# A change to a kernel

A Trainium2 kernel in raw Bass. Each change is traced through the code before it is run; then its result is given, and at the end why.

## The inputs

From the reference program:

~~~python
kernel_name = 'mk_rec_standalone_d1_rec_r8_a6f00c'
_drawn_inputs = setup_inputs
def setup_inputs(seed: int=0):
    np.random.seed(seed)
    _w = jnp.asarray
    def _rec_inputs():
        import jax
        import jax.numpy as jnp
        _rk = jax.random.key(seed)
        r_sequence_ids = jax.random.randint(jax.random.fold_in(_rk, 1), (1024, 200), 35, 109962, jnp.int32)
        return r_sequence_ids
    r_sequence_ids = _rec_inputs()
    def _L0_rec_setup():
        import jax, jax.numpy as jnp
        import numpy as np
        N_ITEMS = 12500
        HIDDEN = 512
        BATCH = 64
        SEQ = 200
        key = jax.random.key(seed)
        k1, k2, k3 = jax.random.split(key, 3)
        sequence_ids = jax.random.randint(k1, (BATCH, SEQ), 0, 13750, dtype=jnp.int64 if jax.config.jax_enable_x64 else jnp.int32)
        emb_table = jax.random.normal(k2, (N_ITEMS, HIDDEN), dtype=jnp.float32) * 0.02
        proj_w = jax.random.normal(k3, (HIDDEN, N_ITEMS), dtype=jnp.float32) * 0.02
        proj_b = jnp.zeros((N_ITEMS,), dtype=jnp.float32)
        return {'sequence_ids': sequence_ids, 'emb_table': emb_table, 'proj_w': proj_w, 'proj_b': proj_b}
    _L0_rec_all = _L0_rec_setup()
    _L0_rec_in = {k: v for k, v in _L0_rec_all.items() if k in ('emb_table', 'proj_w', 'proj_b')}
    del _L0_rec_all
    return {'r_sequence_ids': r_sequence_ids, 'L0_rec_emb_table': _L0_rec_in['emb_table'], 'L0_rec_proj_w': _L0_rec_in['proj_w'], 'L0_rec_proj_b': _L0_rec_in['proj_b']}
def setup_inputs(seed=0):
    import zlib
    import numpy as np
    out = dict(_drawn_inputs(seed))
    spreads = {'L0_rec_proj_b': (0.0, 0.1)}
    factors = {'L0_rec_emb_table': 2.918, 'L0_rec_proj_w': 2.914}
    for name, (base, spread) in spreads.items():
        noise = np.random.default_rng([zlib.crc32(name.encode()), seed]).standard_normal(out[name].shape)
        drawn = base * np.exp(spread * noise) if base else spread * noise
        out[name] = jnp.asarray(drawn.astype(out[name].dtype))
    for name, factor in factors.items():
        out[name] = (out[name] * factor).astype(out[name].dtype)
    return out
~~~

## The kernel

This version passes the check below. Parts that the changes do not touch are left out, as marked.

~~~python
import concourse.bass as bass
from concourse import mybir
from contextlib import ExitStack
def mean_embedding_projection(nc, ids, table, proj, bias, out, FAST=26,
                              JOIN=(0, 10, 14, 17, 20, 22, 24, 26)):
    F32, F32R, BF16 = mybir.dt.float32, mybir.dt.float32r, mybir.dt.bfloat16
    I32, U32 = mybir.dt.int32, mybir.dt.uint32
    ALU, ACT, AX = mybir.AluOpType, mybir.ActivationFunctionType, mybir.AxisListType
    P = 128
    USERS, SEQ = ids.shape
    ITEMS, HID = table.shape
    TILES = USERS // P
    K = HID // P
    TOP = 8
    BW = 500
    NB = ITEMS // BW
    BACK = 1
    TURNS = TOP // BACK
    ROUNDS = 5
    SORTED = ROUNDS * TOP
    REST = SORTED - FAST
    REST_AT = 18
    LISTED = -(-FAST // TOP) * TOP
    RAW, SPLIT, BIAS, ROWS, PLACED, BANKS = 2, 5, 4, 12, 2, 6
    CH = 2
    ON_PE, DIAGS = 1, 4
    EARLY_TILES = 4
    PART_AT = (0, 32, 64)
    BIAS_ROWS = PART_AT[-1] + NB
    COLS = FAST * TILES
    GROUP, STAGE = 2, 6
    AGAIN = LISTED - FAST
    MORE = -(-(SEQ - FAST) // TOP)
    KEY_OPS = 4
    SORT_OPS = KEY_OPS + 2 * ROUNDS
    SORT_FIRST, SORT_AHEAD = 4, 2
    SORT_NEXT, SELECT_NEXT = (3, 7, 11, 15, 19), 23
    TURN_AHEAD, MEAN_AHEAD, REST_AHEAD, SUM_AHEAD = 1, 3, 3, 3
    RAW_AT, PARTS_AT = 2, 3
    VALUES, PLACE, TOTALS, BEFORE = P, P + REST, 2 * P, 2 * P + 2 * TILES
# ... lines 41 to 44 left out
    LOADS = start[-1] + NB
# ... lines 46 to 52 left out
    units = [(q, first + m) for q, first, n in steps for m in range(n)]
    UNITS = len(units)
# ... lines 55 to 57 left out
    joined = [min(r for r, (_, x) in enumerate(units) if x == t) for t in range(TILES)]
# ... lines 59 to 63 left out
    EARLY = joined[EARLY_TILES]
    assert all(not r < EARLY < r + n for r, _, _, n in stores)
    late = sorted({q for q, _ in units[EARLY:]})
    late_first = [min(r for r, (x, _) in enumerate(units) if x == q and r >= EARLY) for q in late]
    late_last = [max(r for r, (x, _) in enumerate(units) if x == q) for q in late]
    def column_due(c):
        t, j = divmod(c, FAST)
        begin, end = joined[t - 1] - MEAN_AHEAD + 1 if t > 1 else 0, joined[t] - SUM_AHEAD
        return begin + (end - begin) * j // (FAST - 1)
    split_due = [None] * SPLIT + [min(last_unit[q - SPLIT] + 1, first_unit[q] - 1) for q in range(SPLIT, LOADS)]
    w_view = proj.rearrange("(k p) n -> p k n", p=P)
    out_view = out.rearrange("(m p) n -> p m n", p=P)
# ... lines 76 to 78 left out
    with ctx:
        def sb(name, shape, dt):
            return ctx.enter_context(nc.sbuf_tensor(name, shape, dt))
        def sem(name):
            return ctx.enter_context(nc.semaphore(name))
# ... lines 84 to 87 left out
        index = sb("index", [P, TILES, SORTED], U32)
# ... lines 89 to 101 left out
        before = sb("before", [P, TILES], F32)
# ... lines 103 to 109 left out
        mask = sb("mask", [P, TILES, FAST], F32)
        diag = sb("diag", [P, DIAGS, P], F32)
        pick = sb("pick", [BIAS_ROWS, NB], BF16)
        placed = sb("placed", [P, PLACED, P], F32)
# ... lines 114 to 117 left out
        rest_rows = sb("rest_rows", [P, HID], F32)
        rest_mean = sb("rest_mean", [P, HID], F32)
        rows = sb("rows", [P, ROWS, HID], F32)
        mean = sb("mean", [P, HID], F32)
        ident = sb("ident", [P, P], F32)
        mean_hi = sb("mean_hi", [P, TILES, K * P], F32R)
        mean_lo = sb("mean_lo", [P, TILES, K * P], F32R)
        fb_key = sb("fb_key", [P, SEQ + AGAIN], F32)
        fb_top = sb("fb_top", [P, TOP], F32)
        fb_index = sb("fb_index", [P, TOP], U32)
        fb_rows = sb("fb_rows", [P, BACK, HID], F32)
        w_raw = sb("w_raw", [P, RAW, K, BW], F32)
        w_hi = sb("w_hi", [P, SPLIT, K, BW], F32R)
        w_lo = sb("w_lo", [P, SPLIT, K, BW], F32R)
        bias_sb = sb("bias_sb", [P, BIAS, BW], F32)
        stage = sb("stage", [P, STAGE, GROUP, BW], F32)
        slot_row = diag[:, 0].bitcast(I32)
        start_area = stage[:].rearrange("p g m n -> p (g m n)")
        valid = start_area[:, 0:TILES * SEQ].rearrange("p (t s) -> p t s", t=TILES)
        over = start_area[:, TILES * SEQ:TILES * (SEQ + MORE)].rearrange("p (t r) -> p t r", t=TILES)
        bias_raw = bias_sb[0:BIAS_ROWS, RAW_AT]
        bias_parts = bias_sb[0:BIAS_ROWS, PARTS_AT].bitcast(BF16)[:, 0:BW]
        acc = ctx.enter_context(nc.psum_tensor("acc", [P, BANKS, 512], F32))
        turned = ctx.enter_context(nc.psum_tensor("turned", [P, K * P], F32))
        sums = ctx.enter_context(nc.psum_tensor("sums", [P, HID], F32))
# ... lines 143 to 158 left out
        s_rest = sem("rests_summed")
# ... lines 160 to 165 left out
        s_added = sem("columns_added_by_tensor")
        s_summed = sem("columns_summed")
        s_cleared = sem("sums_cleared")
        s_mean = sem("means_ready")
# ... lines 170 to 174 left out
        s_fb_rows = sem("branch_rows_gathered")
        s_pool_passed = sem("pool_passed")
        s_dve_passed = sem("dve_passed")
        s_raw = [sem(f"w_loaded{i}") for i in range(RAW)]
        s_bias = [sem(f"bias_loaded{i}") for i in range(BIAS)]
        s_w_hi = sem("w_hi_ready")
        s_w_lo = sem("w_lo_ready")
# ... lines 182 to 185 left out
        s_diag = sem("diagonals_ready")
# ... lines 187 to 192 left out
        block = ctx.enter_context(nc.Block())
        def further(engine, t):
            return engine.value_load(need[0:1, t + TILES:t + TILES + 1], min_val=0, max_val=MORE)
        def further_before(engine, t):
            return engine.value_load(need[0:1, t:t + 1], min_val=0, max_val=MORE * TILES)
        def wait_moved(engine, n):
            if n <= EARLY:
                engine.wait_ge(s_moved_early, n)
            else:
                engine.wait_ge(s_moved, n - EARLY)
        def wait_used(engine, n):
            if n <= FAST * ON_PE:
                engine.wait_ge(s_added, n)
            else:
                engine.wait_ge(s_summed, n - FAST * ON_PE)
        @block.sync
        def _(sp):
            def load_w(q):
                if q >= RAW:
                    sp.wait_ge(s_w_lo, q - RAW + 1)
                sp.dma_start(w_raw[:, q % RAW], w_view[:, :, bass.ts(q % NB, BW)]).then_inc(s_raw[q % RAW], 16)
            def load_bias(i):
                if i == PARTS_AT:
                    sp.wait_ge(s_product, EARLY)
                elif i >= BIAS:
                    sp.wait_ge(s_moved, late_last[i - BIAS] + 1 - EARLY)
                sp.dma_start(bias_sb[:, i % BIAS], bias_view[late[i] % NB:late[i] % NB + 1].to_broadcast([P, BW])).then_inc(
                    s_bias[i % BIAS], 16)
            def store(g):
                r, q, first, n = stores[g]
                wait_moved(sp, r + n)
                sp.dma_start(out_view[:, first:first + n, bass.ts(q % NB, BW)],
                             stage[:, g % STAGE, 0:n]).then_inc(s_stored[g % STAGE], 16)
            sp.dma_start(ids_sb[:, 0], ids_view[:, 0]).then_inc(s_ids0, 16)
            sp.dma_start(ids_sb[:, 1:], ids_view[:, 1:]).then_inc(s_ids, 16)
            for q in range(RAW):
                load_w(q)
            sp.wait_ge(s_bias_zero, 1)
            for at in PART_AT:
                sp.dma_start(bias_raw[at:at + NB], bias_view).then_inc(s_bias_raw, 16)
            for q in range(RAW, SPLIT + RAW):
                load_w(q)
            sp.wait_ge(s_bias_parts, 3)
            for r in range(UNITS):
                for g in range(len(stores)):
                    if stores[g][0] + stores[g][3] - 1 == r:
                        store(g)
                for q in range(SPLIT + RAW, LOADS):
                    if split_due[q - RAW] == r:
                        load_w(q)
                for i in range(len(late)):
                    if r == (joined[EARLY_TILES - 1] if i < PARTS_AT else EARLY if i == PARTS_AT else late_last[i - BIAS]):
                        load_bias(i)
            for i in range(STAGE):
                sp.wait_ge(s_stored[i], 16 * len(range(i, len(stores), STAGE)))
        @block.gpsimd
        def _(pool):
            def alone():
                pool.sem_inc(s_pool_passed, 1)
            pool.memset(ident[:], 0.0).then_inc(s_ident, 1)
            pool.wait_ge(s_ident, 1)
            pool.affine_select(out=ident[:], in_=ident[:], compare_op=ALU.not_equal, fill=1.0, base=0,
                               pattern=[[-1, P]], channel_multiplier=1).then_inc(s_ident, 1)
            pool.iota(limit[:], pattern=[[TOP, MORE]], base=FAST, channel_multiplier=0).then_inc(s_ident, 1)
            pool.iota(slot_row, pattern=[[1, P]], base=0, channel_multiplier=0).then_inc(s_ident, 1)
            pool.iota(slot_col[:], pattern=[[1, 1]], base=0, channel_multiplier=1).then_inc(s_ident, 1)
            pool.memset(ones_b[:], 1.0).then_inc(s_ident, 1)
            pool.wait_ge(s_ident, 6)
            pool.affine_select(out=earlier[:], in_=ones_b[:], compare_op=ALU.is_ge, fill=0.0, base=-1,
                               pattern=[[1, P]], channel_multiplier=-1).then_inc(s_ident, 1)
            def gather(dst, column):
                return pool.indirect_dma_start(
                    out=dst, out_offset=None, in_=table,
                    in_offset=bass.IndirectOffsetOnAxis(ap=column, axis=0),
                    bounds_check=ITEMS - 1, oob_is_err=False)
            for t in range(TILES):
                for j in range(FAST):
                    c = FAST * t + j
                    if j == REST_AT:
                        pool.wait_ge(s_rest_index, t + 1)
                        if t:
                            pool.wait_ge(s_rest, t)
                        else:
                            pool.wait_ge(s_rest_zeroed, 1)
                        alone()
                        gather(rest_rows[:], rest_index[:, t:t + 1]).then_inc(s_rest_rows, 16)
                    if j % TOP == 0:
                        pool.wait_ge(s_index, ROUNDS * t + j // TOP + 1)
                    if c % CH == 0:
                        if c < ROWS:
                            pool.wait_ge(s_zeroed, c // CH + 1)
                        else:
                            wait_used(pool, c - ROWS + CH)
                        alone()
                    elif j % TOP == 0:
                        alone()
                    gather(rows[:, c % ROWS], index[:, t, j:j + 1]).then_inc(s_rows[c % ROWS], 16)
                pool.wait_ge(s_need, 1)
                rounds = further(pool, t)
                with pool.If(rounds > 0):
                    rounds_before = further_before(pool, t)
                    with pool.Fori(0, rounds) as r:
                        for turn in range(TURNS):
                            pool.wait_ge(s_fb_go, TURNS * (rounds_before + r) + (turn + 1))
                            alone()
                            for c in range(BACK):
                                gather(fb_rows[:, c], fb_index[:, BACK * turn + c:BACK * turn + c + 1]).then_inc(
                                    s_fb_rows, 16)
        @block.scalar
        def _(act):
            def clear(g):
                nc.scalar.activation(rows[:, CH * g:CH * (g + 1)].rearrange("p c d -> p (c d)"),
                                     zero[:, 0:1].to_broadcast([P, CH * HID]), ACT.Copy).then_inc(s_zeroed, 1)
            def diagonal(c):
                if c >= DIAGS:
                    act.wait_ge(s_added, c - DIAGS + 1)
                t, j = divmod(c, FAST)
                nc.scalar.activation(diag[:, c % DIAGS], ident[:], ACT.Copy, scale=mask[:, t, j:j + 1]).then_inc(s_diag, 1)
            def move_out(r):
                g = max(x for x in range(len(stores)) if stores[x][0] <= r)
                if r == stores[g][0] and g >= STAGE:
                    act.wait_ge(s_stored[g % STAGE], 16 * (g // STAGE))
                act.wait_ge(s_product, r + 1)
                nc.scalar.activation(stage[:, g % STAGE, r - stores[g][0]], acc[:, r % BANKS, 0:BW],
                                     ACT.Copy).then_inc(s_moved_early, 1)
            def w_high(q):
                if q >= SPLIT:
                    act.wait_ge(s_product, last_unit[q - SPLIT] + 1)
                act.wait_ge(s_raw[q % RAW], 16 * (q // RAW + 1))
                nc.scalar.activation(w_hi[:, q % SPLIT], w_raw[:, q % RAW], ACT.Copy).then_inc(s_w_hi, 1)
            def mean_high(t):
                act.wait_ge(s_turned, t + 1)
                nc.scalar.activation(mean_hi[:, t], turned[:], ACT.Copy).then_inc(s_mean_hi, 1)
            def place(t):
                act.wait_ge(s_rest_index, t + 1)
                nc.scalar.activation(placed[:, t % PLACED], turned[:, 0:P], ACT.Copy).then_inc(s_placed, 1)
            def rest_share(t):
                if t < ON_PE:
                    act.wait_ge(s_added, FAST * (t + 1))
                else:
                    act.wait_ge(s_rest, t + 1)
                nc.scalar.activation(rest_mean[:], turned[:], ACT.Copy,
                                     scale=inv_count[:, t:t + 1]).then_inc(s_rest_mean, 1)
            act.wait_ge(s_const, 1)
            for g in range(ROWS // CH):
                clear(g)
            nc.scalar.activation(rest_rows[:], zero[:, 0:1].to_broadcast([P, HID]), ACT.Copy).then_inc(s_rest_zeroed, 1)
            w_high(0)
            w_high(1)
            act.wait_ge(s_bias_raw, 16 * len(PART_AT))
            nc.scalar.activation(bias_parts, bias_raw, ACT.Copy).then_inc(s_bias_hi, 1)
            act.wait_ge(s_masks, 2)
            for c in range(DIAGS):
                diagonal(c)
            place(0)
            for c in range(DIAGS, FAST):
                diagonal(c)
                if c in (14, 18, 22):
                    w_high(2 + (c - 14) // 4)
            rest_share(0)
            mean_high(0)
            for r in range(UNITS):
                if r in joined[:-1]:
                    place(joined.index(r) + 1)
                if r + TURN_AHEAD in joined[1:]:
                    mean_high(joined.index(r + TURN_AHEAD))
                if r + REST_AHEAD in joined[1:]:
                    rest_share(joined.index(r + REST_AHEAD))
                for q in range(SPLIT, LOADS):
                    if split_due[q] == r:
                        w_high(q)
# ... lines 364 to 366 left out
        def _(dve):
            def alone():
                dve.sem_inc(s_dve_passed, 1)
            def keys(dst, t, step, at):
                dve.tensor_scalar(shift[:], ids_sb[:, t], 0.0, float(ITEMS), ALU.is_lt, ALU.mult).then_inc(step, 1)
                dve.wait_ge(step, at + 1)
                dve.tensor_tensor(dst, shift[:], ids_sb[:, t], ALU.add).then_inc(step, 1)
                dve.wait_ge(step, at + 2)
                dve.tensor_scalar(dst, dst, 0.0, -1.0, ALU.max, ALU.mult).then_inc(step, 1)
                dve.wait_ge(step, at + 3)
                dve.tensor_scalar(dst, dst, float(ITEMS), 0.0, ALU.add, ALU.max).then_inc(step, 1)
                dve.wait_ge(step, at + 4)
            def sort(t, r):
                at = SORT_OPS * t
                if r == 0:
                    keys(key[:], t, s_sort, at)
                eight = top[:, t, TOP * r:TOP * (r + 1)]
                dve.max(eight, key[:]).then_inc(s_sort, 1)
                dve.wait_ge(s_sort, at + KEY_OPS + 2 * r + 1)
                dve.tensor_scalar(index[:, t, TOP * r:TOP * (r + 1)], eight, -1.0, float(ITEMS),
                                  ALU.mult, ALU.add).then_inc(s_index, 1)
                dve.match_replace(key[:], eight, key[:], -1.0).then_inc(s_sort, 1)
                dve.wait_ge(s_sort, at + KEY_OPS + 2 * r + 2)
            def add_further(t):
                rounds = further(dve, t)
                with dve.If(rounds > 0):
                    rounds_before = further_before(dve, t)
                    keys(fb_key[:, 0:SEQ], t, s_fb[t], 0)
                    at = KEY_OPS
                    for r in range(LISTED // TOP):
                        dve.max(fb_top[:], fb_key[:, 0:SEQ]).then_inc(s_fb[t], 1)
                        dve.wait_ge(s_fb[t], at + 2 * r + 1)
                        dve.match_replace(fb_key[:, 0:SEQ], fb_top[:], fb_key[:, 0:SEQ], -1.0).then_inc(s_fb[t], 1)
                        dve.wait_ge(s_fb[t], at + 2 * r + 2)
                    at += 2 * (LISTED // TOP) + 1
                    dve.tensor_copy(fb_key[:, SEQ:], fb_top[:, TOP - AGAIN:]).then_inc(s_fb[t], 1)
                    dve.wait_ge(s_fb[t], at)
                    per_round = TOP + 2
                    with dve.Fori(0, rounds) as r:
                        step = per_round * r + at
                        dve.max(fb_top[:], fb_key[:]).then_inc(s_fb[t], 1)
                        dve.wait_ge(s_fb[t], step + 1)
                        alone()
                        dve.match_replace(fb_key[:], fb_top[:], fb_key[:], -1.0).then_inc(s_fb[t], 1)
                        dve.tensor_scalar(fb_index[:], fb_top[:], -1.0, float(ITEMS), ALU.mult, ALU.add)
                        for turn in range(TURNS):
                            dve.memset(fb_rows[:], 0.0).then_inc(s_fb_go, 1)
                            done = TURNS * (rounds_before + r) + (turn + 1)
                            dve.wait_ge(s_fb_rows, 16 * BACK * done)
                            for c in range(BACK):
                                dve.tensor_tensor(sums[:], sums[:], fb_rows[:, c], ALU.add).then_inc(s_fb[t], 1)
                                dve.wait_ge(s_fb[t], step + (2 + BACK * turn + c + 1))
                            alone()
            def add_column(c):
                t, j = divmod(c, FAST)
                dve.wait_ge(s_rows[c % ROWS], 16 * (c // ROWS + 1))
                if j == 0:
                    dve.wait_ge(s_mean, t)
                    dve.tensor_scalar(sums[:], rows[:, c % ROWS], mask[:, t, j:j + 1], None, ALU.mult).then_inc(s_summed, 1)
                else:
                    dve.wait_ge(s_summed, c - FAST * ON_PE)
                    dve.scalar_tensor_tensor(sums[:], rows[:, c % ROWS], mask[:, t, j:j + 1], sums[:], ALU.mult,
                                             ALU.add).then_inc(s_summed, 1)
            def choose(t):
                if t:
                    dve.wait_ge(s_listed, t)
                dve.tensor_scalar(select[:], slots[:], through[:, t:t + 1], None, ALU.is_lt).then_inc(s_select, 1)
                dve.wait_ge(s_select, 2 * t + 1)
                dve.scalar_tensor_tensor(select[:], slots[:], before[:, t:t + 1], select[:], ALU.is_ge,
                                         ALU.mult).then_inc(s_select, 1)
            def fill_slots(t):
                dve.wait_ge(s_listed, t + 1)
                dve.tensor_scalar(rank[:], turned[:, PLACE:PLACE + 1], -1.0, own_slot[:], ALU.mult, ALU.add).then_inc(s_slot, 1)
                dve.wait_ge(s_slot, 3 * t + 1)
                dve.scalar_tensor_tensor(chosen[:], slots[:, 0:REST], rank[:], turned[:, VALUES:VALUES + REST],
                                         ALU.is_equal, ALU.mult).then_inc(s_slot, 1)
                dve.wait_ge(s_slot, 3 * t + 2)
                dve.tensor_reduce(value[:], chosen[:], AX.X, ALU.add).then_inc(s_slot, 1)
                dve.wait_ge(s_slot, 3 * t + 3)
                dve.tensor_scalar(rest_index[:, t:t + 1], value[:], -1.0, float(ITEMS),
                                  ALU.mult, ALU.add).then_inc(s_rest_index, 1)
            def mean_of(t):
                if t >= ON_PE:
                    dve.wait_ge(s_summed, FAST * (t + 1 - ON_PE))
                else:
                    if t:
                        dve.wait_ge(s_mean, t)
                    dve.memset(sums[:], 0.0).then_inc(s_cleared, 1)
                    dve.wait_ge(s_cleared, t + 1)
                add_further(t)
                if t:
                    dve.wait_ge(s_turned, t)
                dve.wait_ge(s_rest_mean, t + 1)
                dve.scalar_tensor_tensor(mean[:], sums[:], inv_count[:, t:t + 1], rest_mean[:], ALU.mult,
                                         ALU.add).then_inc(s_mean, 1)
            def mean_low(t):
                dve.wait_ge(s_mean_hi, t + 1)
                dve.tensor_tensor(mean_lo[:, t], turned[:], mean_hi[:, t].bitcast(F32), ALU.subtract).then_inc(
                    s_mean_lo, 1)
            def w_low(q):
                dve.wait_ge(s_w_hi, q + 1)
                half = K // 2
                dve.tensor_tensor(w_lo[:, q % SPLIT, 0:half], w_raw[:, q % RAW, 0:half],
                                  w_hi[:, q % SPLIT, 0:half].bitcast(F32), ALU.subtract)
                dve.tensor_tensor(w_lo[:, q % SPLIT, half:], w_raw[:, q % RAW, half:],
                                  w_hi[:, q % SPLIT, half:].bitcast(F32), ALU.subtract).then_inc(s_w_lo, 1)
            def move_out(r):
                q, _ = units[r]
                g = max(x for x in range(len(stores)) if stores[x][0] <= r)
                i = late.index(q)
                if r == late_first[i]:
                    dve.wait_ge(s_bias[i % BIAS], 16 * (i // BIAS + 1))
                if r == stores[g][0] and g >= STAGE:
                    dve.wait_ge(s_stored[g % STAGE], 16 * (g // STAGE))
                dve.wait_ge(s_product, r + 1)
                dve.tensor_tensor(stage[:, g % STAGE, r - stores[g][0]], acc[:, r % BANKS, 0:BW],
                                  bias_sb[:, i % BIAS], ALU.add).then_inc(s_moved, 1)
# ... lines 484 to 489 left out
            dve.wait_ge(s_ids, 16)
            dve.tensor_scalar(valid, ids_sb[:], float(ITEMS), None, ALU.is_lt).then_inc(s_count, 1)
            dve.wait_ge(s_count, 1)
            dve.tensor_reduce(count[:], valid, AX.X, ALU.add).then_inc(s_count, 1)
            dve.wait_ge(s_count, 2)
            dve.tensor_scalar(many[:, 0:TILES], count[:], -float(FAST), 0.0, ALU.add, ALU.max).then_inc(s_count, 1)
            dve.tensor_scalar(many[:, TILES:], count[:], float(SORTED), None, ALU.is_gt).then_inc(s_count, 1)
            dve.tensor_scalar(count1[:], count[:], 1.0, None, ALU.max).then_inc(s_count, 1)
            dve.wait_ge(s_ident, 7)
            dve.tensor_tensor(over, count[:].rearrange("p (t o) -> p t o", o=1).to_broadcast([P, TILES, MORE]),
# ... lines 500 to 529 left out
            low, lowest = (slice(at, at + NB) for at in PART_AT[1:])
            dve.tensor_tensor(pick[:], ident[0:BIAS_ROWS, 0:NB], ident[0:BIAS_ROWS, low], ALU.add).then_inc(s_pick, 1)
            dve.wait_ge(s_pick, 1)
            dve.tensor_tensor(pick[:], pick[:], ident[0:BIAS_ROWS, lowest], ALU.add).then_inc(s_pick, 1)
            w_low(0)
            dve.wait_ge(s_bias_hi, 1)
# ... lines 536 to 552 left out
                sort(1, r)
            w_low(2)
            choose(1)
            for r in range(ROUNDS):
                sort(2, r)
            w_low(3)
            for r in range(ROUNDS):
                sort(3, r)
            mean_of(0)
            mean_low(0)
            fill_slots(1)
            w_low(4)
            for r in range(UNITS):
# ... lines 566 to 569 left out
                for q in range(SPLIT, LOADS):
                    if split_due[q] == r:
                        w_low(q)
                for c in range(FAST * ON_PE, COLS):
                    if column_due(c) == r:
                        add_column(c)
                        t, j = divmod(c, FAST)
                        if SORT_FIRST <= t + SORT_AHEAD < TILES and j in SORT_NEXT:
                            sort(t + SORT_AHEAD, SORT_NEXT.index(j))
                        if t + 1 < TILES and j == SELECT_NEXT:
                            choose(t + 1)
                if r + MEAN_AHEAD in joined[1:]:
                    mean_of(joined.index(r + MEAN_AHEAD))
                if r + TURN_AHEAD + 1 in joined[1:]:
                    mean_low(joined.index(r + TURN_AHEAD + 1))
        @block.tensor
        def _(pe):
            def turn(t):
                pe.wait_ge(s_mean, t + 1)
                if t:
                    pe.wait_ge(s_mean_lo, t)
                for k in range(K):
                    last = nc.tensor.transpose(turned[:, k * P:(k + 1) * P], mean[:, k * P:(k + 1) * P], ident[:])
                last.then_inc(s_turned, 1)
            def list_rest(t):
                pe.wait_ge(s_select, 2 * t + 2)
                if t:
                    pe.wait_ge(s_mean_lo, t)
                nc.tensor.transpose(turned[:, 0:P], select[:], ident[:])
                nc.tensor.matmul(turned[:, VALUES:VALUES + REST], select[:], top[:, t, FAST:SORTED], start=True, stop=True)
                nc.tensor.matmul(turned[:, PLACE:PLACE + 1], select[:], before[:, t:t + 1],
                                 start=True, stop=True).then_inc(s_listed, 1)
            def sum_rest(t, start, stop):
                pe.wait_ge(s_placed, t + 1)
                pe.wait_ge(s_rest_rows, 16 * (t + 1))
                nc.tensor.matmul(turned[:], placed[:, t % PLACED], rest_rows[:], start=start, stop=stop).then_inc(s_rest, 1)
            def sum_column(c):
                t, j = divmod(c, FAST)
                if j == 0:
                    pe.wait_ge(s_placed, t + 1)
                if j == FAST - 1:
                    sum_rest(t, False, False)
                pe.wait_ge(s_rows[c % ROWS], 16 * (c // ROWS + 1))
                pe.wait_ge(s_diag, c + 1)
                nc.tensor.matmul(turned[:], diag[:, c % DIAGS], rows[:, c % ROWS], start=j == 0, stop=j == FAST - 1).then_inc(s_added, 1)
            pe.wait_ge(s_count, 6)
            pe.wait_ge(s_const, 2)
            pe.wait_ge(s_ident, 7)
            nc.tensor.matmul(turned[:, TOTALS:TOTALS + 2 * TILES], ones_b[:], many[:], start=True, stop=True).then_inc(s_totals, 1)
            nc.tensor.matmul(overs[0:1, 0:TILES * MORE], ones[:], start_area[:, TILES * SEQ:TILES * (SEQ + MORE)],
                             start=True, stop=True).then_inc(s_overs, 1)
            pe.wait_ge(s_count, 10)
            nc.tensor.matmul(turned[:, BEFORE:BEFORE + TILES], earlier[:], rest[:], start=True, stop=True).then_inc(s_before, 1)
            pe.wait_ge(s_count, 14)
            list_rest(0)
            for c in range(FAST):
                sum_column(c)
            turn(0)
            pe.wait_ge(s_bias_parts, 3)
            pe.wait_ge(s_pick, 2)
            for r in range(UNITS):
                q, t = units[r]
                if r + REST_AHEAD in joined[ON_PE:]:
                    sum_rest(joined.index(r + REST_AHEAD), True, True)
                if r + TURN_AHEAD in joined[1:]:
                    turn(joined.index(r + TURN_AHEAD))
                if r == joined[t]:
                    pe.wait_ge(s_mean_lo, t + 1)
                    if t + 1 < TILES:
                        list_rest(t + 1)
                if r == first_unit[q]:
                    pe.wait_ge(s_w_lo, q + 1)
                if r >= BANKS:
                    wait_moved(pe, r - BANKS + 1)
                bank = acc[:, r % BANKS, 0:BW]
                for k in range(K):
# ... lines 646 to 654 left out
_INS = ["r_sequence_ids", "L0_rec_emb_table", "L0_rec_proj_w", "L0_rec_proj_b"]
def kernel(**inputs):
# ... lines 657 to 662 left out
    for name in _INS:
        a = _np.ascontiguousarray(inputs[name])
        arrays[f"in_{name}_dram"] = a
        args.append(nc.dram_tensor(f"in_{name}_dram", a.shape, _mybir.dt.from_np(a.dtype), kind="ExternalInput").ap())
    shape = (arrays["in_r_sequence_ids_dram"].shape[0], arrays["in_L0_rec_proj_w_dram"].shape[1])
    args.append(nc.dram_tensor("out_0_dram", shape, _mybir.dt.float32, kind="ExternalOutput").ap())
# ... lines 669 to 672 left out
~~~

## The check

Each version is built for the chip and then run in the instruction-level simulator with its race detector on. The run must end, and the outputs must be finite and agree with the reference within bounds. A version can fail by a data race, a semaphore race, a deadlock, NaN or inf, wrong values, a read of memory that it has not written, or a refusal by the build. The simulator fills memory that was never written with NaN and refuses most reads of bytes that still belong to an earlier tile. The race detector takes semaphore waits and drains, with what follows from them, as order. Queue order serves between TensorE's matmuls and transposes, except in the row-tile case below; on another engine it does not order a compute instruction's write after an earlier compute instruction's read, whatever the distance. It also counts as data races, when nothing orders them, two engines on one PSUM bank and 32-partition quadrant, reads included; two matmuls from different row tiles of one tiling mode into one bank and quadrant; and two Pool instructions in which different Q7 cores both read or both write the same 16 partitions, the cores being counted from each operand's start partition. A wait on an engine's compute instruction covers its earlier compute instructions. Most reads of SBUF or PSUM bytes last written under another tensor's name are refused, padding included.

## Change 1, to the kernel above

~~~diff
--- before.py
+++ after.py
@@ -19,11 +19,12 @@
     ROUNDS = 5
     SORTED = ROUNDS * TOP
     REST = SORTED - FAST
-    REST_AT = 18
+    REST_AT = 14
     LISTED = -(-FAST // TOP) * TOP
     RAW, SPLIT, BIAS, ROWS, PLACED, BANKS = 2, 5, 4, 12, 2, 6
     CH = 2
-    ON_PE, DIAGS = 1, 4
+    ON_PE, DIAGS = (FAST, 10, 6), 4
+    RAW_MORE, MORE_LOADS = 2, 16
     EARLY_TILES = 4
     PART_AT = (0, 32, 64)
     BIAS_ROWS = PART_AT[-1] + NB
@@ -33,8 +34,7 @@
     MORE = -(-(SEQ - FAST) // TOP)
     KEY_OPS = 4
     SORT_OPS = KEY_OPS + 2 * ROUNDS
-    SORT_FIRST, SORT_AHEAD = 4, 2
-    SORT_NEXT, SELECT_NEXT = (3, 7, 11, 15, 19), 23
+    SORT_NEXT, SELECT_NEXT = (1, 5, 9, 13, 17), 19
     TURN_AHEAD, MEAN_AHEAD, REST_AHEAD, SUM_AHEAD = 1, 3, 3, 3
     RAW_AT, PARTS_AT = 2, 3
     VALUES, PLACE, TOTALS, BEFORE = P, P + REST, 2 * P, 2 * P + 2 * TILES
@@ -66,10 +66,19 @@
     late = sorted({q for q, _ in units[EARLY:]})
     late_first = [min(r for r, (x, _) in enumerate(units) if x == q and r >= EARLY) for q in late]
     late_last = [max(r for r, (x, _) in enumerate(units) if x == q) for q in late]
+    by_pe = [t < len(ON_PE) and j >= FAST - ON_PE[t] for t in range(TILES) for j in range(FAST)]
+    nth = [sum(by_pe[x] == by_pe[c] for x in range(c)) for c in range(COLS)]
+    assert all(n % CH == 0 for n in ON_PE)
     def column_due(c):
         t, j = divmod(c, FAST)
-        begin, end = joined[t - 1] - MEAN_AHEAD + 1 if t > 1 else 0, joined[t] - SUM_AHEAD
-        return begin + (end - begin) * j // (FAST - 1)
+        if by_pe[c]:
+            return joined[t] - 2 - (FAST - 1 - j) // 3
+        begin, end = joined[t - 1] - 2 if t > 1 else 0, joined[t] - SUM_AHEAD
+        return begin + (end - begin) * j // (FAST - 1 - (ON_PE[t] if t < len(ON_PE) else 0))
+    raw_slot = [q % (RAW + RAW_MORE) if q < MORE_LOADS else q % RAW for q in range(LOADS)]
+    raw_turn = [sum(raw_slot[x] == raw_slot[q] for x in range(q + 1)) for q in range(LOADS)]
+    raw_last = [max((x for x in range(q) if raw_slot[x] == raw_slot[q]), default=None) for q in range(LOADS)]
+    assert MORE_LOADS < JOIN[TILES // 2]
     split_due = [None] * SPLIT + [min(last_unit[q - SPLIT] + 1, first_unit[q] - 1) for q in range(SPLIT, LOADS)]
     w_view = proj.rearrange("(k p) n -> p k n", p=P)
     out_view = out.rearrange("(m p) n -> p m n", p=P)
@@ -120,6 +129,12 @@
         rows = sb("rows", [P, ROWS, HID], F32)
         mean = sb("mean", [P, HID], F32)
         ident = sb("ident", [P, P], F32)
+        with ExitStack() as over_means:
+            raw_more = []
+            for part in ("hi", "lo"):
+                over_means.enter_context(nc.sbuf_tensor(f"before_raw_{part}", [P, TILES // 2, K * P], F32))
+                raw_more.append(over_means.enter_context(nc.sbuf_tensor(f"raw_at_{part}", [P, K, BW], F32)))
+                over_means.enter_context(nc.sbuf_tensor(f"behind_raw_{part}", [P, TILES // 2 * K * P - K * BW], F32))
         mean_hi = sb("mean_hi", [P, TILES, K * P], F32R)
         mean_lo = sb("mean_lo", [P, TILES, K * P], F32R)
         fb_key = sb("fb_key", [P, SEQ + AGAIN], F32)
@@ -127,11 +142,17 @@
         fb_index = sb("fb_index", [P, TOP], U32)
         fb_rows = sb("fb_rows", [P, BACK, HID], F32)
         w_raw = sb("w_raw", [P, RAW, K, BW], F32)
+        with ExitStack() as over_halves:
+            last_halves = []
+            for part in ("hi", "lo"):
+                over_halves.enter_context(nc.sbuf_tensor(f"before_diags_{part}", [P, SPLIT - 1, K, BW], F32))
+                last_halves.append(over_halves.enter_context(nc.sbuf_tensor(f"diags_at_{part}", [P, K * BW], F32)))
         w_hi = sb("w_hi", [P, SPLIT, K, BW], F32R)
         w_lo = sb("w_lo", [P, SPLIT, K, BW], F32R)
         bias_sb = sb("bias_sb", [P, BIAS, BW], F32)
         stage = sb("stage", [P, STAGE, GROUP, BW], F32)
         slot_row = diag[:, 0].bitcast(I32)
+        first_diags = [half[:, P * i:P * (i + 1)] for half in last_halves for i in range(K * BW // P)]
         start_area = stage[:].rearrange("p g m n -> p (g m n)")
         valid = start_area[:, 0:TILES * SEQ].rearrange("p (t s) -> p t s", t=TILES)
         over = start_area[:, TILES * SEQ:TILES * (SEQ + MORE)].rearrange("p (t r) -> p t r", t=TILES)
@@ -175,7 +196,7 @@
         s_fb_rows = sem("branch_rows_gathered")
         s_pool_passed = sem("pool_passed")
         s_dve_passed = sem("dve_passed")
-        s_raw = [sem(f"w_loaded{i}") for i in range(RAW)]
+        s_raw = [sem(f"w_loaded{i}") for i in range(RAW + RAW_MORE)]
         s_bias = [sem(f"bias_loaded{i}") for i in range(BIAS)]
         s_w_hi = sem("w_hi_ready")
         s_w_lo = sem("w_lo_ready")
@@ -200,17 +221,18 @@
                 engine.wait_ge(s_moved_early, n)
             else:
                 engine.wait_ge(s_moved, n - EARLY)
-        def wait_used(engine, n):
-            if n <= FAST * ON_PE:
-                engine.wait_ge(s_added, n)
-            else:
-                engine.wait_ge(s_summed, n - FAST * ON_PE)
+        def wait_used(engine, c):
+            engine.wait_ge(s_added if by_pe[c] else s_summed, nth[c] + 1)
+        def raw(q):
+            return w_raw[:, raw_slot[q]] if raw_slot[q] < RAW else raw_more[raw_slot[q] - RAW][:]
+        def diagonal_of(c):
+            return first_diags[c] if c < FAST else diag[:, nth[c] % DIAGS]
         @block.sync
         def _(sp):
             def load_w(q):
-                if q >= RAW:
-                    sp.wait_ge(s_w_lo, q - RAW + 1)
-                sp.dma_start(w_raw[:, q % RAW], w_view[:, :, bass.ts(q % NB, BW)]).then_inc(s_raw[q % RAW], 16)
+                if raw_last[q] is not None:
+                    sp.wait_ge(s_w_lo, raw_last[q] + 1)
+                sp.dma_start(raw(q), w_view[:, :, bass.ts(q % NB, BW)]).then_inc(s_raw[raw_slot[q]], 16)
             def load_bias(i):
                 if i == PARTS_AT:
                     sp.wait_ge(s_product, EARLY)
@@ -230,15 +252,16 @@
             sp.wait_ge(s_bias_zero, 1)
             for at in PART_AT:
                 sp.dma_start(bias_raw[at:at + NB], bias_view).then_inc(s_bias_raw, 16)
-            for q in range(RAW, SPLIT + RAW):
+            first_loads = [q for q in range(LOADS) if raw_last[q] is None or raw_last[q] < SPLIT]
+            for q in first_loads[RAW:]:
                 load_w(q)
             sp.wait_ge(s_bias_parts, 3)
             for r in range(UNITS):
                 for g in range(len(stores)):
                     if stores[g][0] + stores[g][3] - 1 == r:
                         store(g)
-                for q in range(SPLIT + RAW, LOADS):
-                    if split_due[q - RAW] == r:
+                for q in range(len(first_loads), LOADS):
+                    if split_due[raw_last[q]] == r:
                         load_w(q)
                 for i in range(len(late)):
                     if r == (joined[EARLY_TILES - 1] if i < PARTS_AT else EARLY if i == PARTS_AT else late_last[i - BIAS]):
@@ -282,7 +305,7 @@
                         if c < ROWS:
                             pool.wait_ge(s_zeroed, c // CH + 1)
                         else:
-                            wait_used(pool, c - ROWS + CH)
+                            wait_used(pool, c - ROWS + CH - 1)
                         alone()
                     elif j % TOP == 0:
                         alone()
@@ -304,10 +327,10 @@
                 nc.scalar.activation(rows[:, CH * g:CH * (g + 1)].rearrange("p c d -> p (c d)"),
                                      zero[:, 0:1].to_broadcast([P, CH * HID]), ACT.Copy).then_inc(s_zeroed, 1)
             def diagonal(c):
-                if c >= DIAGS:
-                    act.wait_ge(s_added, c - DIAGS + 1)
+                if c >= FAST + DIAGS:
+                    act.wait_ge(s_added, nth[c] - DIAGS + 1)
                 t, j = divmod(c, FAST)
-                nc.scalar.activation(diag[:, c % DIAGS], ident[:], ACT.Copy, scale=mask[:, t, j:j + 1]).then_inc(s_diag, 1)
+                nc.scalar.activation(diagonal_of(c), ident[:], ACT.Copy, scale=mask[:, t, j:j + 1]).then_inc(s_diag, 1)
             def move_out(r):
                 g = max(x for x in range(len(stores)) if stores[x][0] <= r)
                 if r == stores[g][0] and g >= STAGE:
@@ -318,19 +341,22 @@
             def w_high(q):
                 if q >= SPLIT:
                     act.wait_ge(s_product, last_unit[q - SPLIT] + 1)
-                act.wait_ge(s_raw[q % RAW], 16 * (q // RAW + 1))
-                nc.scalar.activation(w_hi[:, q % SPLIT], w_raw[:, q % RAW], ACT.Copy).then_inc(s_w_hi, 1)
+                if q == SPLIT - 1:
+                    act.wait_ge(s_added, FAST)
+                act.wait_ge(s_raw[raw_slot[q]], 16 * raw_turn[q])
+                nc.scalar.activation(w_hi[:, q % SPLIT], raw(q), ACT.Copy).then_inc(s_w_hi, 1)
             def mean_high(t):
                 act.wait_ge(s_turned, t + 1)
+                if t == TILES // 2:
+                    act.wait_ge(s_w_lo, MORE_LOADS)
                 nc.scalar.activation(mean_hi[:, t], turned[:], ACT.Copy).then_inc(s_mean_hi, 1)
             def place(t):
                 act.wait_ge(s_rest_index, t + 1)
                 nc.scalar.activation(placed[:, t % PLACED], turned[:, 0:P], ACT.Copy).then_inc(s_placed, 1)
             def rest_share(t):
-                if t < ON_PE:
-                    act.wait_ge(s_added, FAST * (t + 1))
-                else:
-                    act.wait_ge(s_rest, t + 1)
+                if t < len(ON_PE):
+                    act.wait_ge(s_added, sum(ON_PE[0:t + 1]))
+                act.wait_ge(s_rest, t + 1)
                 nc.scalar.activation(rest_mean[:], turned[:], ACT.Copy,
                                      scale=inv_count[:, t:t + 1]).then_inc(s_rest_mean, 1)
             act.wait_ge(s_const, 1)
@@ -342,22 +368,27 @@
             act.wait_ge(s_bias_raw, 16 * len(PART_AT))
             nc.scalar.activation(bias_parts, bias_raw, ACT.Copy).then_inc(s_bias_hi, 1)
             act.wait_ge(s_masks, 2)
-            for c in range(DIAGS):
+            for c in range(8):
                 diagonal(c)
             place(0)
-            for c in range(DIAGS, FAST):
+            for c in range(8, FAST):
                 diagonal(c)
-                if c in (14, 18, 22):
-                    w_high(2 + (c - 14) // 4)
+            w_high(2)
+            w_high(3)
             rest_share(0)
             mean_high(0)
+            w_high(4)
             for r in range(UNITS):
                 if r in joined[:-1]:
                     place(joined.index(r) + 1)
                 if r + TURN_AHEAD in joined[1:]:
                     mean_high(joined.index(r + TURN_AHEAD))
-                if r + REST_AHEAD in joined[1:]:
-                    rest_share(joined.index(r + REST_AHEAD))
+                for t in range(1, TILES):
+                    if r + (2 if t < len(ON_PE) else REST_AHEAD) == joined[t]:
+                        rest_share(t)
+                for c in range(FAST, COLS):
+                    if by_pe[c] and column_due(c) == r + 1:
+                        diagonal(c)
                 for q in range(SPLIT, LOADS):
                     if split_due[q] == r:
                         w_high(q)
@@ -424,7 +455,7 @@
                     dve.wait_ge(s_mean, t)
                     dve.tensor_scalar(sums[:], rows[:, c % ROWS], mask[:, t, j:j + 1], None, ALU.mult).then_inc(s_summed, 1)
                 else:
-                    dve.wait_ge(s_summed, c - FAST * ON_PE)
+                    dve.wait_ge(s_summed, nth[c])
                     dve.scalar_tensor_tensor(sums[:], rows[:, c % ROWS], mask[:, t, j:j + 1], sums[:], ALU.mult,
                                              ALU.add).then_inc(s_summed, 1)
             def choose(t):
@@ -445,15 +476,14 @@
                 dve.wait_ge(s_slot, 3 * t + 3)
                 dve.tensor_scalar(rest_index[:, t:t + 1], value[:], -1.0, float(ITEMS),
                                   ALU.mult, ALU.add).then_inc(s_rest_index, 1)
+            def sum_further(t):
+                if t:
+                    dve.wait_ge(s_summed, nth[FAST * (t + 1) - 1 - (ON_PE[t] if t < len(ON_PE) else 0)] + 1)
+                else:
+                    dve.memset(sums[:], 0.0).then_inc(s_cleared, 1)
+                    dve.wait_ge(s_cleared, 1)
+                add_further(t)
             def mean_of(t):
-                if t >= ON_PE:
-                    dve.wait_ge(s_summed, FAST * (t + 1 - ON_PE))
-                else:
-                    if t:
-                        dve.wait_ge(s_mean, t)
-                    dve.memset(sums[:], 0.0).then_inc(s_cleared, 1)
-                    dve.wait_ge(s_cleared, t + 1)
-                add_further(t)
                 if t:
                     dve.wait_ge(s_turned, t)
                 dve.wait_ge(s_rest_mean, t + 1)
@@ -466,9 +496,9 @@
             def w_low(q):
                 dve.wait_ge(s_w_hi, q + 1)
                 half = K // 2
-                dve.tensor_tensor(w_lo[:, q % SPLIT, 0:half], w_raw[:, q % RAW, 0:half],
+                dve.tensor_tensor(w_lo[:, q % SPLIT, 0:half], raw(q)[:, 0:half],
                                   w_hi[:, q % SPLIT, 0:half].bitcast(F32), ALU.subtract)
-                dve.tensor_tensor(w_lo[:, q % SPLIT, half:], w_raw[:, q % RAW, half:],
+                dve.tensor_tensor(w_lo[:, q % SPLIT, half:], raw(q)[:, half:],
                                   w_hi[:, q % SPLIT, half:].bitcast(F32), ALU.subtract).then_inc(s_w_lo, 1)
             def move_out(r):
                 q, _ = units[r]
@@ -553,11 +583,10 @@
                 sort(1, r)
             w_low(2)
             choose(1)
+            w_low(3)
             for r in range(ROUNDS):
                 sort(2, r)
-            w_low(3)
-            for r in range(ROUNDS):
-                sort(3, r)
+            sum_further(0)
             mean_of(0)
             mean_low(0)
             fill_slots(1)
@@ -570,16 +599,22 @@
                 for q in range(SPLIT, LOADS):
                     if split_due[q] == r:
                         w_low(q)
-                for c in range(FAST * ON_PE, COLS):
-                    if column_due(c) == r:
+                for t in range(1, len(ON_PE)):
+                    if r + 2 == joined[t]:
+                        mean_of(t)
+                for c in range(FAST, COLS):
+                    if not by_pe[c] and column_due(c) == r:
                         add_column(c)
                         t, j = divmod(c, FAST)
-                        if SORT_FIRST <= t + SORT_AHEAD < TILES and j in SORT_NEXT:
-                            sort(t + SORT_AHEAD, SORT_NEXT.index(j))
-                        if t + 1 < TILES and j == SELECT_NEXT:
+                        if 1 < t and t + 1 < TILES and j in SORT_NEXT:
+                            sort(t + 1, SORT_NEXT.index(j))
+                        if t + 1 < TILES and j == (SELECT_NEXT if t > 1 else 15):
                             choose(t + 1)
-                if r + MEAN_AHEAD in joined[1:]:
-                    mean_of(joined.index(r + MEAN_AHEAD))
+                for t in range(1, TILES):
+                    if r + MEAN_AHEAD == joined[t]:
+                        sum_further(t)
+                        if t >= len(ON_PE):
+                            mean_of(t)
                 if r + TURN_AHEAD + 1 in joined[1:]:
                     mean_low(joined.index(r + TURN_AHEAD + 1))
         @block.tensor
@@ -599,19 +634,19 @@
                 nc.tensor.matmul(turned[:, VALUES:VALUES + REST], select[:], top[:, t, FAST:SORTED], start=True, stop=True)
                 nc.tensor.matmul(turned[:, PLACE:PLACE + 1], select[:], before[:, t:t + 1],
                                  start=True, stop=True).then_inc(s_listed, 1)
-            def sum_rest(t, start, stop):
+            def sum_rest(t):
                 pe.wait_ge(s_placed, t + 1)
                 pe.wait_ge(s_rest_rows, 16 * (t + 1))
-                nc.tensor.matmul(turned[:], placed[:, t % PLACED], rest_rows[:], start=start, stop=stop).then_inc(s_rest, 1)
+                nc.tensor.matmul(turned[:], placed[:, t % PLACED], rest_rows[:], start=t > 0,
+                                 stop=not 0 < t < len(ON_PE)).then_inc(s_rest, 1)
             def sum_column(c):
                 t, j = divmod(c, FAST)
                 if j == 0:
                     pe.wait_ge(s_placed, t + 1)
-                if j == FAST - 1:
-                    sum_rest(t, False, False)
                 pe.wait_ge(s_rows[c % ROWS], 16 * (c // ROWS + 1))
-                pe.wait_ge(s_diag, c + 1)
-                nc.tensor.matmul(turned[:], diag[:, c % DIAGS], rows[:, c % ROWS], start=j == 0, stop=j == FAST - 1).then_inc(s_added, 1)
+                pe.wait_ge(s_diag, nth[c] + 1)
+                nc.tensor.matmul(turned[:], diagonal_of(c), rows[:, c % ROWS], start=j == 0,
+                                 stop=t > 0 and j == FAST - 1).then_inc(s_added, 1)
             pe.wait_ge(s_count, 6)
             pe.wait_ge(s_const, 2)
             pe.wait_ge(s_ident, 7)
@@ -624,15 +659,20 @@
             list_rest(0)
             for c in range(FAST):
                 sum_column(c)
+            sum_rest(0)
             turn(0)
             pe.wait_ge(s_bias_parts, 3)
             pe.wait_ge(s_pick, 2)
             for r in range(UNITS):
-                q, t = units[r]
-                if r + REST_AHEAD in joined[ON_PE:]:
-                    sum_rest(joined.index(r + REST_AHEAD), True, True)
+                for t in range(1, TILES):
+                    if r == (column_due(FAST * (t + 1) - ON_PE[t]) if t < len(ON_PE) else joined[t] - REST_AHEAD):
+                        sum_rest(t)
+                for c in range(FAST, COLS):
+                    if by_pe[c] and column_due(c) == r:
+                        sum_column(c)
                 if r + TURN_AHEAD in joined[1:]:
                     turn(joined.index(r + TURN_AHEAD))
+                q, t = units[r]
                 if r == joined[t]:
                     pe.wait_ge(s_mean_lo, t + 1)
                     if t + 1 < TILES:
~~~

### Trace

**Step 1. The hunks in order.**
- Constants: REST_AT goes from 18 to 14, ON_PE becomes (26, 10, 6), RAW_MORE=2, MORE_LOADS=16, and SORT_NEXT and SELECT_NEXT move earlier.
- Schedule tables: `by_pe`, `nth`, a new `column_due`, `raw_slot`, `raw_turn`, `raw_last`.
- SBUF: `raw_at_hi/lo` lie over `mean_hi/lo`. `diags_at_hi/lo` lie over the last slot of `w_hi/lo`.
- `s_raw` grows to four semaphores. `wait_used` takes a column.
- SP: weight loads use four slots while q < 16, then two.
- Pool: the wait argument becomes `c - ROWS + CH - 1`.
- ACT: 26 separate early diagonals, new waits in `w_high`, `mean_high` and `rest_share`, and diagonals inside the unit loop.
- DVE: `sum_further` is split from `mean_of`; sorts and choices move.
- PE: `sum_rest(0)` comes last; tiles 1 and 2 put 10 and 6 columns into `turned`.

**Step 2. Do the overlays match byte for byte?** K=4. `before_raw` is 4·512·4 = 8192 B, `raw_at` 4·500·4 = 8000, `behind_raw` 48·4 = 192. The total is 16384, equal to `mean_hi` at 8·512·4. `before_diags` is 32000 and `diags_at` 8000, together 40000, equal to `w_hi`. All are multiples of 32 bytes, so padding shifts nothing, and no space is added. Each half yields 2000//128 = 15 diagonals, so 30 cover the 26.

**Step 3. Can `mean_hi[:, 4]` meet a live raw load?** The raw bytes lie exactly under tiles 4 to 7; tiles 0 to 3 use the first 8192 bytes. The last load into slots 2 and 3 is q=15. `mean_high(4)` has `act.wait_ge(s_w_lo, MORE_LOADS)`, that is 16, so `w_low(15)` has finished, and behind it the DMA and `w_high(15)`. `mean_low(4)` waits `s_mean_hi` ≥ 5, which inherits this. Both names are written before they are read. Tile 4 joins at step 20 and q=15 is split before its own first unit, so the wait can be met.

**Step 4. Can `w_hi[:, 4]` overwrite a diagonal still being read?** `if q == SPLIT - 1: act.wait_ge(s_added, FAST)` puts `w_high(4)` after all 26 reads. `w_low(4)` waits `s_w_hi` ≥ 5, so the low half is covered too. Slots 0 to 3 do not touch the diagonal bytes. Columns 0..25 have their own places, so dropping the ACT reuse wait there is sound.

**Step 5. Later diagonals.** Tile 1 gives PE j ≥ 16, so c=42 has nth=26 and slot 2. The wait is `s_added >= nth[c] - DIAGS + 1` = 23. For c=46, nth=30, the wait is 27, which is column 42, the previous user of that slot. PE waits `s_diag >= nth[c] + 1`, and ACT issues them in the same order. `slot_row` in `diag[:, 0]` is first overwritten at nth=28, far behind the masks.

**Step 6. Gather slots.** At c=12 Pool waits on column 1: `s_added` ≥ 2. At c=50 it waits on column 39, a DVE one with nth=13: `s_summed` ≥ 14. At c=54 it waits on column 43, nth=27: `s_added` ≥ 28. FAST and all counts are even, so no pair is split between engines. The wait on the later member covers both.

**Step 7. Raw slots.** `raw_last` for q = 9, 15, 16, 17, 18 is 5, 11, 12, 13, 16. `first_loads` is 0..8, contiguous, so `range(len(first_loads), LOADS)` starts at 9 and every `split_due[raw_last[q]]` is a number. Each reload waits `s_w_lo` ≥ raw_last+1, and each read waits 16·raw_turn, so no two loads in flight share a semaphore.

**Step 8. Is accumulation in `turned` intact?** For tile 0, column 0 has start=True, no column stops, and `sum_rest(0)` has start False and stop True. For tile 1, `sum_rest(1)` starts without stopping, columns 42..51 add, and 51 stops. Tile 2 is the same with 72..77. Between them PE writes only `acc`, in other banks: `turn(1)` comes at joined[1]-1 and `list_rest(2)` at joined[1]. Before `sum_rest(1)`, the wait `s_placed` ≥ 2 follows `fill_slots(1)` and the copy, so its readers are done. `rest_share(1)` waits `s_added` ≥ 36 and `s_rest` ≥ 2.

**Step 9. Does the split of `mean_of` leave `sums` exposed?** The last DVE column of tile 1, j=15, is due at joined[1]-3, and `sum_further(1)` runs in that same turn after it. `mean_of(1)` runs at joined[1]-2, before the column loop whose first tile-2 column is due that turn, and that column still waits `s_mean` ≥ 2. For tile 2 the divisor 19 reaches j=19 in the same way. Tiles from 3 on finish both at joined-3. The `sum_further` wait gives nth of the last DVE column plus one, 16 for tile 1.

**Step 10. Deadlock around the first join.** The gap of ten one-tile steps suggests joined[1]=10; the lines building `steps` are left out. The dues are then c=42 at 5, 43-45 at 6, 46-48 at 7, 49-51 at 8. Gather 42 needs DVE column 31, due 2; gather 48 needs 37, due 5; gather 50 needs 39, due 6. ACT at r=6 needs `s_added` up to 29, columns PE runs at r=6 from diagonals made one turn earlier. ACT at r=8 waits for PE columns due 8, whose diagonals came at ACT r=7. PE needs output moves only up to unit 2 by then. No cycle.

**Step 11. Deadlock in the further branch.** `sum_further(1)` may wait for Pool's branch rows, which come after gather 51. The last gather waits on column 39, already summed by DVE. Ten PE columns fit in twelve slots, so this does not depend on later DVE work. Tile 2 has six.

**Step 12. The remainder rows.** Pool at j=14 waits `s_rest_index` and `s_rest` ≥ t. For t=1 it comes after gather 39, needing column 27, due at 0. `sum_rest(0)` precedes `turn(0)`. `rest_mean` is rewritten only after PE has passed `turn(t-1)`, which waited for the mean.

**Step 13. Sorts and startup.** `sort(2)` stays before the loop; sorts 3 to 7 run at tiles 2 to 6, j = 1..17, and the choice at 19 is still a DVE column for tile 2. Tile 1 chooses at j=15, its last. ACT issues `w_high(2)` after `place(0)`, which needs `fill_slots(0)`; that call lies in omitted lines 500 to 529. `w_low(2)` and `w_low(3)` need no mean, and `w_high(4)` stands before `place(1)`. The loop variable `t` on PE is restored by the moved `q, t = units[r]`.

**Step 14. Weighing.** No fault was found. The riskiest access is the write of `mean_hi[:, 4]` over `raw_at_hi`, closed by `act.wait_ge(s_w_lo, MORE_LOADS)`; next is `w_hi[:, 4]` over the diagonals, closed by `act.wait_ge(s_added, FAST)`. The omitted schedule lines leave a small deadlock risk. The forecast is that the version passes.

Verdict before the run: it passes the check (chance of passing: 83 in 100).

### Result

The version passed the check. It also gave the right result on a Trainium2 chip.

## Why change 1 passed

A near version deadlocked:

~~~text
DeadlockException: Deadlock detected!
simulate(): machine quiescent with 7 timeline(s) still parked — deadlock:
  Core 0: DVE waits for an instruction of its own.
  The program has branches, so an instruction said to be still to come may never run.
  Core 0: DVE is stuck at I-3096 (TensorScalarPtr, kernel.py:456): means_ready (Sem136) is 1 and must be >= 2. DVE I-3115 (TensorScalarPtr, kernel.py:490) would add 1, but comes 11 instructions after this wait, on the same engine; 6 more instructions would add to it.
[cut]
~~~

From that version to this one:

~~~diff
--- before.py
+++ after.py
@@ -600,4 +600,7 @@
                     if split_due[q] == r:
                         w_low(q)
+                for t in range(1, len(ON_PE)):
+                    if r + 2 == joined[t]:
+                        mean_of(t)
                 for c in range(FAST, COLS):
                     if not by_pe[c] and column_due(c) == r:
@@ -611,6 +614,6 @@
                     if r + MEAN_AHEAD == joined[t]:
                         sum_further(t)
-                    if r + (2 if t < len(ON_PE) else MEAN_AHEAD) == joined[t]:
-                        mean_of(t)
+                        if t >= len(ON_PE):
+                            mean_of(t)
                 if r + TURN_AHEAD + 1 in joined[1:]:
                     mean_low(joined.index(r + TURN_AHEAD + 1))
~~~

The tightest place is the hand-over of `sums` from tile 1 to tile 2 on DVE. `column_due` puts column 52 (tile 2, j=0) at `joined[1] - 2`, and `add_column` issues `dve.wait_ge(s_mean, t)` with t=2 before its `tensor_scalar`. Only `mean_of(1)` raises `s_mean` from 1 to 2, and it too runs on DVE at `joined[1] - 2`. In this version the `mean_of(t)` loop for `t < len(ON_PE)` stands above the column loop, so the increment precedes the wait in the stream.

In the near version `mean_of(1)` stood after the column loop in the same turn. Its message fits exactly: DVE stuck at a TensorScalarPtr, `means_ready` 1 and must be 2, the increment "11 instructions after this wait, on the same engine". That is the `tensor_scalar` of `add_column`.

Merging `mean_of(1)` into `sum_further(1)` at `joined[1] - 3` was not the choice: PE columns 49 to 51 are due only at `joined[1] - 2`, and the mean needs them through `rest_share(1)`. Tiles from 3 on have no PE columns and do both at `joined[t] - 3`.

The deciding rule comes from the code and the message: an engine's wait cannot be met by an increment later in its own stream.

The trace in hindsight. The forecast held. Step 9 decided it: it places `mean_of(1)` ahead of the column loop at `joined[1] - 2` and names the `s_mean` ≥ 2 wait. Recounted: nth of column 41 is 15, so the wait is 16; column 42 has nth 26 and is due five turns before the join; `first_loads` is 0 to 8. Step 10 takes `joined[1]` as 10 although the lines building `steps` are left out, and step 13 assumes `fill_slots(0)` lies in lines left out. The pass settles both deadlock doubts in the simulator, and the right result on the chip agrees for the run made.

To carry over. When one engine's loop has per-turn due times and a call that signals is split off or moved, list for each turn the calls in stream order and check that the increment stands before the same engine's wait due in that turn.
